# Deeper prefetch of the S0 fetch tiles in the H loop, a new PSUM pair order for MEAN1, and rescheduled weight turns, operand splits and self adds

A Trainium2 kernel in raw Bass, reviewed for correctness before it was run.

## The reference

~~~python
import numpy as np
import jax
import jax.numpy as jnp
def _softmax(x, axis=-1):
    return jax.nn.softmax(x, axis=axis)
def _gelu(x):
    return jax.nn.gelu(x, approximate=True)
def _silu(x):
    return jax.nn.silu(x)
def _sigmoid(x):
    return jax.nn.sigmoid(x)
def _layernorm(x, axis=-1, eps=1e-05):
    m = jnp.mean(x, axis=axis, keepdims=True)
    v = jnp.var(x, axis=axis, keepdims=True)
    return (x - m) / jnp.sqrt(v + eps)
def _scatter_add(tgt, idx, src, axis=0):
    return tgt.at[idx].add(src)
def _segment_sum(src, seg, n):
    return jax.ops.segment_sum(src, seg, n)
kernel_name = 'mk_gnn_resnorm_d2_gnn_r8_790b30'
def setup_inputs(seed: int=0):
    np.random.seed(seed)
    _w = jnp.asarray
    def _rec_inputs():
        import jax
        import jax.numpy as jnp
        _gk = jax.random.key(seed)
        x = -0.0002117 + 1 * jax.random.normal(jax.random.fold_in(_gk, 1), (1250, 1024), jnp.float32)
        src = jax.random.randint(jax.random.fold_in(_gk, 2), (20000,), 0, 1250, jnp.int32)
        dst = jax.random.randint(jax.random.fold_in(_gk, 3), (20000,), 0, 1250, jnp.int32)
        _o = jnp.argsort(dst, stable=True)
        src = src[_o]
        dst = dst[_o]
        return (x, src, dst)
    x, src, dst = _rec_inputs()
    def _L0_gnn_setup():
        import jax, jax.numpy as jnp
        import numpy as np
        N_NODES = 3125
        N_EDGES = 50000
        D = 1024
        def _sage_layer(h, edge_src, edge_dst, deg_inv, W_self, W_neigh, b):
            msg = h[edge_src]
            agg = jax.ops.segment_sum(msg, edge_dst, num_segments=h.shape[0])
            mean = agg * deg_inv[:, None]
            return h @ W_self + mean @ W_neigh + b
        key = jax.random.key(seed)
        ks = jax.random.split(key, 8)
        s = 1.0 / np.sqrt(D)
        return {'x': jax.random.normal(ks[0], (N_NODES, D), dtype=jnp.float32), 'edge_src': jax.random.randint(ks[1], (N_EDGES,), 0, N_NODES, dtype=jnp.int32), 'edge_dst': jax.random.randint(ks[2], (N_EDGES,), 0, N_NODES, dtype=jnp.int32), 'W_self0': jax.random.normal(ks[3], (D, D), dtype=jnp.float32) * s, 'W_neigh0': jax.random.normal(ks[4], (D, D), dtype=jnp.float32) * s, 'b0': jnp.zeros((D,), dtype=jnp.float32), 'W_self1': jax.random.normal(ks[5], (D, D), dtype=jnp.float32) * s, 'W_neigh1': jax.random.normal(ks[6], (D, D), dtype=jnp.float32) * s, 'b1': jnp.zeros((D,), dtype=jnp.float32)}
    _L0_gnn_all = _L0_gnn_setup()
    _L0_gnn_in = {k: v for k, v in _L0_gnn_all.items() if k in ('W_self0', 'W_neigh0', 'b0', 'W_self1', 'W_neigh1', 'b1')}
    del _L0_gnn_all
    def _L1_gnn_setup():
        import jax, jax.numpy as jnp
        import numpy as np
        N = 2500
        E = 40000
        D_IN = 1024
        D_OUT = 1024
        key = jax.random.key(seed)
        k1, k2, k3, k4 = jax.random.split(key, 4)
        x = jax.random.normal(k1, (N, D_IN), dtype=jnp.float32)
        edge_index = jax.random.randint(k2, (2, E), 0, N, dtype=jnp.int64)
        W = jax.random.normal(k3, (D_OUT, D_IN), dtype=jnp.float32) * (1.0 / np.sqrt(D_IN))
        b = jax.random.normal(k4, (D_OUT,), dtype=jnp.float32) * 0.01
        return {'x': x, 'edge_index': edge_index, 'W': W, 'b': b}
    _L1_gnn_all = _L1_gnn_setup()
    _L1_gnn_in = {k: v for k, v in _L1_gnn_all.items() if k in ('W', 'b')}
    del _L1_gnn_all
    return {'x': x, 'src': src, 'dst': dst, 'L0_gnn_W_self0': _L0_gnn_in['W_self0'], 'L0_gnn_W_neigh0': _L0_gnn_in['W_neigh0'], 'L0_gnn_b0': _L0_gnn_in['b0'], 'L0_gnn_W_self1': _L0_gnn_in['W_self1'], 'L0_gnn_W_neigh1': _L0_gnn_in['W_neigh1'], 'L0_gnn_b1': _L0_gnn_in['b1'], 'L1_gnn_W': _L1_gnn_in['W'], 'L1_gnn_b': _L1_gnn_in['b']}
def reference(x, src, dst, L0_gnn_W_self0, L0_gnn_W_neigh0, L0_gnn_b0, L0_gnn_W_self1, L0_gnn_W_neigh1, L0_gnn_b1, L1_gnn_W, L1_gnn_b):
    import jax
    import jax.numpy as jnp
    def _L0_gnn_ref(x, edge_src, edge_dst, W_self0, W_neigh0, b0, W_self1, W_neigh1, b1):
        import jax, jax.numpy as jnp
        import numpy as np
        N_NODES = 3125
        N_EDGES = 50000
        D = 1024
        def _sage_layer(h, edge_src, edge_dst, deg_inv, W_self, W_neigh, b):
            msg = h[edge_src]
            agg = jax.ops.segment_sum(msg, edge_dst, num_segments=h.shape[0])
            mean = agg * deg_inv[:, None]
            return h @ W_self + mean @ W_neigh + b
        N = x.shape[0]
        deg = jax.ops.segment_sum(jnp.ones_like(edge_dst, dtype=x.dtype), edge_dst, num_segments=N)
        deg_inv = 1.0 / jnp.maximum(deg, 1.0)
        h = jax.nn.relu(_sage_layer(x, edge_src, edge_dst, deg_inv, W_self0, W_neigh0, b0))
        out = _sage_layer(h, edge_src, edge_dst, deg_inv, W_self1, W_neigh1, b1)
        return out
    def _L1_gnn_ref(x, edge_index, W, b):
        import jax, jax.numpy as jnp
        import numpy as np
        N = 2500
        E = 40000
        D_IN = 1024
        D_OUT = 1024
        num_nodes = x.shape[0]
        self_idx = jnp.arange(num_nodes, dtype=edge_index.dtype)
        ei = jnp.concatenate([edge_index, jnp.stack([self_idx, self_idx], axis=0)], axis=1)
        row, col = (ei[0], ei[1])
        h = jnp.einsum('nd,od->no', x, W) + b
        deg = jnp.zeros((num_nodes,), dtype=h.dtype).at[row].add(1.0)
        deg_inv_sqrt = deg ** (-0.5)
        norm = deg_inv_sqrt[row] * deg_inv_sqrt[col]
        msg = norm[:, None] * h[col]
        out = jax.ops.segment_sum(msg, row, num_segments=num_nodes)
        return out
    edge_index = jnp.stack([src, dst])
    x = _layernorm(x + _L0_gnn_ref(x, src, dst, L0_gnn_W_self0, L0_gnn_W_neigh0, L0_gnn_b0, L0_gnn_W_self1, L0_gnn_W_neigh1, L0_gnn_b1), axis=-1)
    x = _layernorm(x + _L1_gnn_ref(x, edge_index, L1_gnn_W, L1_gnn_b), axis=-1)
    return x
_drawn_inputs = setup_inputs
def setup_inputs(seed=0):
    import zlib
    import numpy as np
    out = dict(_drawn_inputs(seed))
    spreads = {'L0_gnn_b0': (0.0, 0.1), 'L0_gnn_b1': (0.0, 0.1)}
    factors = {'L1_gnn_b': 6.73}
    for name, (base, spread) in spreads.items():
        noise = np.random.default_rng([zlib.crc32(name.encode()), seed]).standard_normal(out[name].shape)
        drawn = base * np.exp(spread * noise) if base else spread * noise
        out[name] = jnp.asarray(drawn.astype(out[name].dtype))
    for name, factor in factors.items():
        out[name] = (out[name] * factor).astype(out[name].dtype)
    return out
~~~

## The kernel before

This version passed the check below.

Parts that the change does not touch are left out, as marked.

~~~python
from contextlib import ExitStack
import concourse.bass as bass
from concourse import mybir
P = 128
T = 128
EP = 125
BANK = 512
WINDOW = 48
NO_NODE = 4095
SKIP = 1 << 22
KEY_SHIFT = 2048
EPS = 1e-5
F32 = mybir.dt.float32
F32R = mybir.dt.float32r
I32 = mybir.dt.int32
ACT = mybir.ActivationFunctionType
ALU = mybir.AluOpType
AX_X = mybir.AxisListType.X
def build(nc, x, src, dst, w_self0, w_neigh0, b0, w_self1, w_neigh1, b1, w_gcn, b_gcn, out):
    N, D = x.shape
    E = src.shape[0]
    NT = -(-N // T)
    LAST = N - (NT - 1) * T
    KD = D // P
    EC = E // EP
    GROUPS = NT
    RUN = EC // GROUPS
    HALO = RUN + 2 * WINDOW
    PER = NT * T
    PW = 2 * T
    PANEL = PER * PW
    PSIZE = NT * PW
    CELLS = PER * PER
    PAD_E = E + 2 * WINDOW
    KEY_LOAD, PAIR_KEYS = 1000, 8
    WIDE = 4 * T
    assert D == KD * P and E == EC * EP and EC == GROUPS * RUN and PER * KD == NT * D
    assert N < KEY_SHIFT - 1 and SKIP > CELLS and WIDE == BANK and KD == 8 and NT == 10
    CHUNKS = ((0, 2), (2, 4), (6, 2), (8, 2))
    CHUNKS0 = ((0, 4), (4, 4), (8, 2))
    NEEDS = (3, 7, 9, GROUPS)
    LATE_K = (4, 5, 6, 7, 0, 1, 2, 3)
    BLOCK_ORDER = (6, 4, 5, 7, 0, 1, 2, 3)
    N0, S0, GCN = range(3)
    HALF = NT // 2
    KH = KD // 2
    HD = D // 2
    XOP = HALF * KH * 2 * T
    WOP = KH * 2 * HD
    OPS = NT * D
    PRODUCT_BANKS = ((0, 1, 2, 3, 4), (0, 1, 2, 3, 4), (5, 6, 7, 0, 1), (2, 3, 4, 5, 6), (7, 0, 1, 2, 3), (7, 0, 1, 2, 3), (4, 5, 6, 7, 0))
    assert NT == 2 * HALF and KD == 2 * KH and HALF == 5 and XOP + WOP <= OPS and HD == BANK
    with ExitStack() as ctx:
        def sb(name, shape, dt):
            return ctx.enter_context(nc.sbuf_tensor(name, shape, dt))
        def sem(name):
            return ctx.enter_context(nc.semaphore(name))
        def sems(name, n):
            return [sem(f"{name}{i}") for i in range(n)]
        def dram(name, shape, dt=F32):
            return nc.dram_tensor(name, shape, dt, kind="Internal").ap()
        s0t_scr = dram("s0t_scr", [KD, P, PER])
        left_scr = dram("left_scr", [7, P, XOP])
        y_scr = dram("y_scr", [N, D])
# ... lines 65 to 71 left out
        U_AT, WX_AT, R_AT, E_AT, END = (base + n for n in (0, 81920, 163840, 188416, 197120))
# ... lines 73 to 80 left out
        raw = at("raw", [P, 2, D], F32, R_AT)
        xin = at("xin", [P, 2, D], F32, R_AT + 8192)
        panel_tiles = at("panel_tiles", [P, 3 * PER], F32R, R_AT)
        outb = at("outb", [P, 2, D], F32, R_AT + 16384)
# ... lines 85 to 87 left out
        pairs = at("pairs", [P, EC], F32, E_AT + 7808)
        late = at("late", [P, 2, D], F32, E_AT)
        spare = [at(f"spare{i}", [P, D], F32, U_AT + (i + 1) * 4 * OPS - 4 * D) for i in range(2)]
        w = wx[:, 0:KD * 2 * D].rearrange("p (k h d) -> p k h d", k=KD, h=2)
# ... lines 92 to 120 left out
        ps = ctx.enter_context(nc.psum_tensor("ps", [P, 8, BANK], F32))
        u_flat = u[:, :, :, :, :].rearrange("p a t h d -> p (a t h d)")
        raw_slots = [raw[:, 0, :], raw[:, 1, :], outb[:, 0, :], outb[:, 1, :], late[:, 0, :], late[:, 1, :]]
        E_WORDS = GROUPS * HALO
        EDGES_AT, KEYS_AT = 6 * D, 7 * D + BANK
# ... lines 126 to 128 left out
        ZERO_RUN = CELLS // P // 4
# ... lines 130 to 135 left out
        XT_AT = KD * 2 * D
# ... lines 137 to 142 left out
        right_op = [u_flat[:, i * OPS + XOP:i * OPS + XOP + WOP].rearrange("p (k h j) -> p k h j", k=KH, h=2) for i in range(2)]
        blocks = [buf.rearrange("p a (b j) -> p (a b) j", j=HD) for buf in (raw[:, :, :], outb[:, :, :], late[:, :, :], xin[:, :, :])]
        b11, b21, b12, b22 = [[blocks[i] for i in order] for order in ((0, 0), (1, 3), (2, 2), (3, 1))]
        result = [u1, s1]
# ... lines 147 to 154 left out
                 by_pair(left_part(1, 0)), by_pair(left_part(1, 1))]
        rights = [[b11[g], b21[g], t2[g], b11[g], b12[g], b22[g], b21[g]] for g in range(2)]
        def product_bank(g, i, p):
            return (PRODUCT_BANKS[i][p] + g) % 8
        def copied(g, i, p):
            return (bank_copied, HALF * (2 * g + i) + p + 1)
        def summed(g, i, p):
            return (combined, HALF * (5 * g + i - 2) + p + 1)
        def yd_of(t):
            first = OPS + 2 * D * t if t < HALF else 2 * D * (t - HALF)
            return wx[:, first:first + 2 * D].rearrange("p (h d) -> p h d", h=2)
        def quarter(buf, j):
            return buf.rearrange("p a d -> p (a d)")[:, j * BANK:j * BANK + WIDE]
        staged = [quarter(outb[:, :, :], j) for j in range(4)]
        fetched = [quarter(xin[:, :, :], j) for j in range(4)]
        g_out = [buf.rearrange("p (n h j) -> p n h j", h=2, j=T)
                 for buf in (outb[:, 0, :], outb[:, 1, :], raw[:, 0, :], dinv_row[:, :, :].rearrange("p a j -> p (a j)"))]
        def by_tile(ap):
            return ap.rearrange("p (n j) -> p n j", j=T)
        def rows(t):
            return LAST if t == NT - 1 else T
        def pair_bank(i):
            return ps[:, 2 * i:2 * i + 2, :].rearrange("p a b -> p (a b)")
        def acc_pair(q, t):
            if q == N0:
                return t % 2
            if q == GCN:
                return (1, 3, 0)[t % 3]
            return (2 * NT + t) % 3
        def acc_index(q, t):
            return {N0: 0, "MEAN1": NT, GCN: 2 * NT}[q] + t
        edges_pad = sem("edges_pad")
        edges_copied = sem("edges_copied")
        edges_in = sem("edges_in")
        pads_set = sem("pads_set")
        zeros_ready = sem("zeros_ready")
        ident_zero = sem("ident_zero")
        ident_ready = sem("ident_ready")
        ones_ready = sem("ones_ready")
        cleared_in = sem("cleared_in")
        cleared_out = sem("cleared_out")
        diagonal_set = sem("diagonal_set")
        prep = sem("prep")
        bad_ready = sem("bad_ready")
# ... lines 199 to 217 left out
        m2_full = sems("m2_full", 4)
        s0_stored = sems("s0_stored", 4)
        s0_in = sems("s0_in", 4)
        g_stored = sems("g_stored", 4)
        stored = sems("stored", 2)
        res_full = sems("res_full", 2)
        wt_in = sems("wt_in", 2)
        wt_stored = sems("wt_stored", 2)
        block_in = sems("block_in", 4)
        left_hi = sem("left_hi")
# ... lines 228 to 272 left out
        h_free = sem("h_free")
        h_sum = sem("h_sum")
        h_done = sem("h_done")
        pad_zero = sem("pad_zero")
# ... lines 277 to 293 left out
        raw_slot, raw_count, loads = {}, {}, [0] * 6
        for l in (N0, S0, GCN):
            for k in range(KD):
                raw_slot[l, k] = 4 + k % 2 if l == GCN else k % 4
                loads[raw_slot[l, k]] += 1
                raw_count[l, k] = loads[raw_slot[l, k]]
        S0_STEPS = [(c, k) for c in range(3) for k in (LATE_K if c == 2 else range(KD))]
        S0_BLOCKS = [(c, d) for c in range(3) for d in BLOCK_ORDER]
        H_BLOCKS = [(c, d) for c in range(4) for d in range(KD)]
        def s0_bank_free(bank):
            return 2 * KD + BLOCK_ORDER.index(bank) + 1
        def h_bank(m):
            return (4 + m) % 6
        def g_bank(m):
            return (0, 1, 2, 3, 6, 7)[m % 6]
        def node_cols(chunk):
            return min(chunk[1] * T, N - chunk[0] * T)
        def xk_count(i):
            return 16 * (i // 4 + 1 + max(0, i // 4 - 2 * KD // 4 + 1))
        def lines(chunk):
            t0, n = chunk
            return slice(t0 * T, (t0 + n) * T)
        def node_rows(t):
            return slice(t * T, min((t + 1) * T, N))
        def s0_used_by(i):
            return (s0_full, KD * (i // KD + 1)) if i % KD == KD - 1 else (s0_used, (KD - 1) * (i // KD) + i % KD + 1)
        def last_use(k):
            return s0_used_by(2 * KD + LATE_K.index(k))
        def w_row(l, k, h):
            return u_flat[:, (2 * k + h) * D:(2 * k + h + 1) * D] if l == GCN else w[:, k, h, :]
        def u0_part(k, h, d):
# ... lines 325 to 327 left out
        def _(sp):
            def load_x(t):
                if t >= 2:
                    sp.wait_ge(xt_turned, t - 1)
                sp.dma_start(xin[0:rows(t), t % 2, :], x[node_rows(t), :]).then_inc(x_full[t % 2], 16)
            def load_w(l, k):
                slot = raw_slot[l, k]
                sp.dma_start(raw_slots[slot], weights[l][k * P:(k + 1) * P, :]).then_inc(raw_full[slot], 16)
            def load_panels(table, c, where, full):
                t0, n = CHUNKS[c]
                for i in range(n // 2):
                    p = t0 // 2 + i
                    sp.dma_start(where[:, :, i, :].bitcast(F32), table[p * PANEL:(p + 1) * PANEL, :].rearrange(
                        "(k p j) o -> p k (j o)", p=P, j=PW)).then_inc(full[c], 16)
            def load_tile(t):
                sp.dma_start(g_tile[:, t % 2, :, :].bitcast(F32), xt_scr[t, :, :, :]).then_inc(xt_full[t % 2], 16)
            def load_block(g, r, c):
                i = {(0, 0): (0, 0), (1, 0): (1, 3), (0, 1): (2, 2), (1, 1): (3, 1)}[r, c][g]
                weight = (w_neigh1, w_self1)[g]
# ... lines 347 to 359 left out
            def load_chunk_1(c):
# ... lines 361 to 364 left out
                else:
                    sp.wait_ge(h_full, KD * (c - 1))
                    sp.wait_ge(dsum_done, sum(n for _, n in CHUNKS[:c - 1]) // 2)
                for b in range(c + 1):
                    sp.wait_ge(scattered_in[b], 16 * RUN * (NEEDS[b] - (NEEDS[b - 1] if b else 0)))
# ... lines 370 to 383 left out
            for i, (c, k) in enumerate(S0_STEPS):
# ... lines 385 to 389 left out
                if i == 0:
                    sp.wait_ge(acc_full, acc_index(N0, NT - 2) + 1)
                    sp.wait_ge(xt_stored[0], 16 * NT // 2)
                elif i == 2:
                    sp.wait_ge(acc_full, acc_index(N0, NT - 1) + 1)
                    sp.wait_ge(xt_stored[1], 16 * NT // 2)
                elif i >= 4:
# ... lines 397 to 402 left out
                    sp.dma_start(slot.rearrange("p (n j) -> p n j", n=n), xt_scr[t0:t0 + n, :, k, :].rearrange("t p j -> p t j")
                                 ).then_inc(xk_full[i % 4], 16)
                else:
                    for h in range(2):
                        sp.dma_start(by_tile(slot[:, h * n * T:(h + 1) * n * T]), xt_scr[t0:t0 + n, :, k, h * T:(h + 1) * T].rearrange(
                            "t p j -> p t j")).then_inc(xk_full[i % 4], 16)
                if i == 21:
                    load_chunk_1(0)
            sp.wait_ge(m1_full[0], 16)
            load_chunk_1(1)
            sp.wait_ge(xt_turned, NT)
            for m, (c, d) in enumerate(H_BLOCKS):
                for i in [S0_BLOCKS.index((b, d)) for b in {0: (0,), 1: (0, 1), 2: (1,), 3: (2,)}[c]]:
                    sp.wait_ge(s0_stored[i % 4], 16 * (i // 4 + 1))
                if m >= 4:
                    sp.wait_ge(h_sum, m - 3)
                sp.dma_start(fetched[m % 4][:, 0:CHUNKS[c][1] * T], s0t_scr[d, :, lines(CHUNKS[c])]).then_inc(s0_in[m % 4], 16)
                if m in (15, 19):
                    load_chunk_1(2 + m // 17)
                if m == 0:
                    load_block(0, 0, 0)
                    sp.dma_start(bias[:, :], b1.rearrange("(a d) -> a d", a=1).broadcast_to([P, D])).then_inc(bias_full, 16)
                if m == 4:
                    sp.wait_ge(batch_ready, GROUPS)
                    load_block(0, 0, 1)
                if m == 24:
                    for j in range(4):
                        sp.wait_ge(s0_stored[j], 16 * 6)
                    load_block(0, 1, 0)
            sp.wait_ge(h_sum, KD * 4)
            load_block(0, 1, 1)
            for i in range(7):
                store_left(i)
                if i >= 3:
                    sp.wait_ge(right_lo, i + 1)
                    load_block(1, *{3: (0, 0), 4: (0, 1), 5: (1, 0), 6: (1, 1)}[i])
            for i in range(7):
                load_left(i)
                if i == 1:
                    for t in range(3):
                        load_stage(t)
                if i >= 4:
                    for t in {4: (3,), 5: (4, 5), 6: (6, 7)}[i]:
                        sp.wait_ge(self_added, t - 2)
                        load_stage(t)
            for t in range(8, NT):
                sp.wait_ge(self_added, t - 2)
                load_stage(t)
            for t in range(NT):
                if t < 3:
                    sp.wait_ge(right_lo, 11 if t == 0 else 14)
                else:
                    sp.wait_ge(acc_full, acc_index("MEAN1", t - 3) + 1)
                table = adj_in[t // 2 * PANEL:(t // 2 + 1) * PANEL, :].rearrange("(k p j) o -> p k (j o)", p=P, j=PW)
                sp.dma_start(p1_tile[t].bitcast(F32), table[:, :, t % 2 * T:(t % 2 + 1) * T]).then_inc(p1_full[t % 3], 16)
                if t < KD:
                    if t < 2:
                        sp.wait_ge(right_lo, 12)
                    else:
                        sp.wait_ge(wt_stored[t % 2], 16 * (t // 2))
                    sp.dma_start(late[:, t % 2, :], w_gcn[t * P:(t + 1) * P, :]).then_inc(wt_in[t % 2], 16)
            sp.wait_ge(scattered_out, 16 * EC)
            sp.wait_ge(acc_full, acc_index("MEAN1", NT - 2) + 1)
            load_panels(adj_out, 0, m2_panels[0], m2_full)
            sp.wait_ge(stage_sum, NT)
            sp.dma_start(bias[:, :], b_gcn.rearrange("(a d) -> a d", a=1).broadcast_to([P, D])).then_inc(bias_full, 16)
            for s in range(2):
                sp.wait_ge(wt_stored[s], 16 * KD // 2)
            load_w(GCN, 0)
            load_w(GCN, 1)
            sp.wait_ge(acc_full, acc_index("MEAN1", NT - 1) + 1)
            for c in range(1, 4):
                if c == 3:
                    sp.wait_ge(g_full, KD * 2)
                    sp.wait_ge(s_step, NT * 2)
                load_panels(adj_out, c, m2_panels[c], m2_full)
# ... lines 479 to 481 left out
            for t in range(NT):
# ... lines 483 to 487 left out
                if t >= 2:
                    sp.wait_ge(acc_full, acc_index(GCN, t - 2) + 1)
                if t in [t0 for t0, n in CHUNKS[1:]]:
                    c = [t0 for t0, n in CHUNKS].index(t)
                    for j in range(4):
                        sp.wait_ge(g_stored[j], 16 * 2 * (c + 1))
                load_tile(t)
                if t == 1:
# ... lines 496 to 501 left out
                    for s in range(2):
                        sp.wait_ge(stored[s], 16 * NT // 2)
                        sp.dma_start(xin[:, s, :], y_scr[node_rows(s), :]).then_inc(res_full[s], 16)
                if t >= 2:
                    sp.wait_ge(acc_free, acc_index(GCN, t - 2) + 1)
                    sp.dma_start(xin[0:rows(t), t % 2, :], y_scr[node_rows(t), :]).then_inc(res_full[t % 2], 16)
            sp.wait_ge(stored[0], 16 * NT)
            sp.wait_ge(stored[1], 16 * (NT + 1))
# ... lines 510 to 567 left out
        def _(act):
# ... lines 569 to 576 left out
            def split_hi(l, k):
                act.wait_ge(raw_full[raw_slot[l, k]], 16 * raw_count[l, k])
                if l == S0:
                    act.wait_ge(*((w_used, k + 1) if k < KD - 1 else (acc_full, acc_index(N0, NT - 1) + 1)))
                elif l == GCN and k < 5:
                    act.wait_ge(acc_full, acc_index("MEAN1", NT - 1) + 1)
                elif l == GCN and k == 5:
                    act.wait_ge(g_full, 2 * KD)
# ... lines 585 to 589 left out
            def evict_hi(q, t):
                act.wait_ge(acc_full, acc_index(q, t) + 1)
                if t == 6:
                    act.wait_ge(cleared_in, 16 * 4)
# ... lines 594 to 612 left out
            def store_s0(i):
                c, d = S0_BLOCKS[i]
                act.wait_ge(s0_free, i + 1)
                act.dma_start(s0t_scr[d, :, lines(CHUNKS0[c])], staged[i % 4][:, 0:CHUNKS0[c][1] * T]).then_inc(s0_stored[i % 4], 16)
            act.wait_ge(b0c_ready, 1)
            for i, (c, d) in enumerate(S0_BLOCKS):
# ... lines 619 to 621 left out
                if i >= 4:
                    act.wait_ge(s0_stored[i % 4], 16 * (i // 4))
                width = CHUNKS0[c][1] * T
                nc.scalar.activation(staged[i % 4][:, 0:width], ps[:, d, 0:width], ACT.Identity, bias=b0c[:, d:d + 1]).then_inc(s0_free, 1)
                store_s0(i)
            def u1_high(half, t0):
                act.wait_ge(product, HALF * (13 + half))
                act.wait_ge(*summed(0, 6, HALF - 1))
                if t0 > 0:
                    act.wait_ge(self_added, NT - 1 + half)
# ... lines 632 to 661 left out
                    act.wait_ge(dsum_done, NT // 2)
                else:
                    act.wait_ge(left_lo, 7)
                nc.scalar.activation(result[g][:, p, HD:D], ps[:, product_bank(g, 0, p), :], ACT.Copy).then_inc(bank_copied, 1)
            def evict_11(g, p):
                act.wait_ge(product, HALF * (7 * g + 1) + p + 1)
                nc.scalar.activation(result[g][:, p, 0:HD], ps[:, product_bank(g, 0, p), :], ACT.Copy).then_inc(bank_copied, 1)
            for m, (c, d) in enumerate(H_BLOCKS):
                act.wait_ge(h_sum, m + 1)
                t0 = CHUNKS[c][0]
                cell = ht[:, d, t0 * T:t0 * T + node_cols(CHUNKS[c])]
                nc.scalar.activation(cell, cell, ACT.Relu).then_inc(h_done, 1)
                if m == 27:
                    act.wait_ge(dscale_step, 1)
                    nc.scalar.activation(dsqrt[:, :], dsum[:, :], ACT.Sqrt).then_inc(dsqrt_done, 1)
                if m == 28:
                    left_high(0)
                if m == 29:
                    right_high(0)
            for n in range(14):
                g, i = n // 7, n % 7
                if n + 1 < 7:
                    left_high(n + 1)
                for p in range(HALF):
                    if i == 0:
                        keep_first(g, p)
                    elif i == 1:
                        evict_11(g, p)
                    if p == 0 and n + 1 < 14:
                        right_high(n + 1)
                if n == 12:
                    for t0 in (0, HALF):
                        u1_high(0, t0)
# ... lines 695 to 699 left out
            for t in range(NT):
# ... lines 701 to 706 left out
                if 1 <= t <= KD:
                    k = t - 1
                    act.wait_ge(wt_turned, k + 1)
                    nc.scalar.activation(late[:, k % 2, :], pair_bank(3), ACT.Copy).then_inc(wt_copied, 1)
                    act.wait_ge(wt_copied, k + 1)
                    act.dma_start(wt_scr.rearrange("(k p) o -> p k o", p=P)[:, :, k * P:(k + 1) * P],
                                  late[:, k % 2, :].rearrange("p (k o) -> p k o", k=KD)).then_inc(wt_stored[k % 2], 16)
            def store_g(m):
                c, d = H_BLOCKS[m]
                t0, n = CHUNKS[c]
                act.wait_ge(g_hi_done, m + 1)
                act.wait_ge(g_free, m + 1)
                act.dma_start(xt_scr[t0:t0 + n, :, d, :].rearrange("t p j -> p t j"), g_out[m % 4][:, 0:n, :, :].rearrange("p n h j -> p n (h j)")
                              ).then_inc(g_stored[m % 4], 16)
            for m, (c, d) in enumerate(H_BLOCKS):
                act.wait_ge(g_full, m + 1)
                if m == 0:
                    act.wait_ge(acc_free, acc_index("MEAN1", NT - 1) + 1)
                    for s in range(2):
                        act.wait_ge(stored[s], 16 * NT // 2)
# ... lines 727 to 750 left out
        def _(dve):
# ... lines 752 to 813 left out
            def repeats(g):
                STEPS = 9
# ... lines 816 to 836 left out
            def evict_lo(q, t):
                dve.wait_ge(u_hi_done, t + 1)
                nc.vector.tensor_tensor(u[:, :, t, 1, :], pair_bank(acc_pair(q, t)).rearrange("p (a j) -> p a j", a=2),
                                        u[:, :, t, 0, :].bitcast(F32), ALU.subtract).then_inc(acc_free, 1)
            def newton(root, value, spare, step, done):
                dve.wait_ge(step, done)
# ... lines 843 to 850 left out
            def half_stats(s, n):
                nc.vector.bn_stats(stats[:, s, n, :], outb[:, s, n * BANK:(n + 1) * BANK]).then_inc(stats_done, 1)
            def norm(t, n, width):
                s = t % 2
                one = slice(s, s + 1)
# ... lines 856 to 949 left out
            def after_product(g, i, p):
# ... lines 951 to 956 left out
                elif i == 3:
                    dve.wait_ge(*summed(g, 2, p))
                    dve.wait_ge(right_lo, 7 * g + 3)
                    dve.wait_ge(right_sum, 4 * g + 4)
                    nc.vector.tensor_tensor(c21, bank, c12, ALU.add).then_inc(combined, 1)
                elif i == 4:
                    dve.wait_ge(*summed(g, 3, p))
                    if g == 0:
                        dve.wait_ge(left_lo, 5)
# ... lines 966 to 970 left out
                elif i == 6:
                    if g == 1:
                        dve.wait_ge(self_added, HALF + p + 1)
                    nc.vector.tensor_tensor(c21, c21, bank, ALU.subtract).then_inc(combined, 1)
            def stage_bias(t):
                dve.wait_ge(stage_in[t % 3], 16 * (t // 3 + 1))
                if t == 0:
                    dve.wait_ge(bias_full, 16)
                nc.vector.tensor_tensor(stage[t % 3], stage[t % 3], bias[:, :], ALU.add).then_inc(stage_sum, 1)
            def add_self(t):
                dve.wait_ge(stage_sum, t + 1)
                if t < HALF:
                    dve.wait_ge(*summed(1, 3, t))
                    dve.wait_ge(*copied(1, 1, t))
                else:
                    dve.wait_ge(*summed(1, 4, t - HALF))
                nc.vector.tensor_tensor(s1[:, t, :], s1[:, t, :], stage[t % 3], ALU.add).then_inc(self_added, 1)
            def u1_low(half, t0):
                dve.wait_ge(u1_hi_done, 2 * half + t0 // HALF + 1)
                nc.vector.tensor_tensor(u[:, half, t0:t0 + HALF, 1, :], u1[:, t0:t0 + HALF, half * HD:(half + 1) * HD],
                                        u[:, half, t0:t0 + HALF, 0, :].bitcast(F32), ALU.subtract).then_inc(u1_lo_done, 1)
            for m, (c, d) in enumerate(H_BLOCKS):
                t0, n = CHUNKS[c]
                width = node_cols(CHUNKS[c])
                row = dinv_row[:, c % 2, 0:width]
                if d == 0:
                    dve.wait_ge(deg_full, c + 1)
                    if c >= 2:
                        dve.wait_ge(dcol_full, c - 1)
                    nc.vector.tensor_scalar(row, ps[:, 6 + c % 2, 0:width], 1.0, None, ALU.max).then_inc(deg_read, 1)
                    dve.wait_ge(deg_read, c + 1)
                    nc.vector.reciprocal(row, row).then_inc(dinv_row_done, 1)
                    dve.wait_ge(dinv_row_done, c + 1)
                cell = ht[:, d, t0 * T:t0 * T + width]
                dve.wait_ge(h_full, m + 1)
                if m == 0:
                    nc.vector.memset(ht[:, :, N:PER], 0.0).then_inc(pad_zero, 1)
                nc.vector.tensor_tensor(cell, ps[:, h_bank(m), 0:width], row, ALU.mult).then_inc(h_free, 1)
                dve.wait_ge(h_free, m + 1)
                dve.wait_ge(s0_in[m % 4], 16 * (m // 4 + 1))
                nc.vector.tensor_tensor(cell, cell, fetched[m % 4][:, 0:width], ALU.add).then_inc(h_sum, 1)
                if 1 <= d <= n // 2:
                    done = t0 // 2 + d
                    nc.vector.tensor_reduce(dpart[:, :], m1_panels[c][:, :, d - 1, :].bitcast(F32), AX_X, ALU.add).then_inc(dsum_part, 1)
                    dve.wait_ge(dsum_part, done)
                    nc.vector.tensor_tensor(dsum[:, :], dsum[:, :], dpart[:, :], ALU.add).then_inc(dsum_done, 1)
                    dve.wait_ge(dsum_done, done)
                    if done == NT // 2:
                        nc.vector.tensor_scalar(dsum[:, :], dsum[:, :], 1.0, None, ALU.add).then_inc(dscale_step, 1)
                if d == 5:
                    dve.wait_ge(dcol_full, c + 1)
                    nc.vector.tensor_copy(dinv[:, t0:t0 + n], ps[:, 6 + c % 2, 0:n]).then_inc(dcol_read, 1)
                if m == 26:
                    right_sums(0, 0)
                elif m == 29:
                    left_low(0)
                elif m == 30:
                    right_low(0)
            dve.wait_ge(pad_zero, 1)
            for n in range(14):
                g, i = n // 7, n % 7
                if n < 6:
                    left_low(n + 1)
                for p in range(HALF):
                    if i >= 2:
                        after_product(g, i, p)
                    if p == 0 and n < 13:
                        right_low(n + 1)
                    if n == 0 and p == 1:
                        for j in range(3):
                            left_sums(j)
                        right_sums(0, 1)
                    elif (n, p) == (1, 1):
                        right_sums(0, 2)
                    elif (n, p) == (1, 2):
                        right_sums(0, 3)
                        dve.wait_ge(dsqrt_done, 1)
                        nc.vector.reciprocal(dscale[:, :], dsqrt[:, :]).then_inc(dscale_step, 1)
                        newton(dscale[:, :], dsum[:, :], dsqrt[:, :], dscale_step, 2)
# ... lines 1050 to 1059 left out
                    elif (n, p) == (9, 1):
                        stage_bias(0)
                    elif (n, p) in ((9, 2), (9, 3)):
                        stage_bias(p - 1)
                    elif n == 10 and p >= 2:
                        add_self(p - 2)
                    elif n == 11 and p in (1, 2):
                        stage_bias(p + 2)
                        add_self(p + 2)
                    elif n == 11 and p == 3:
                        stage_bias(5)
                    elif n == 12 and p in (1, 2, 3):
                        if p > 1:
                            stage_bias(p + 4)
                        add_self(p + 4)
                    elif n == 13 and p < 2:
                        stage_bias(p + 8)
                        add_self(p + 8)
                    elif n == 13 and p >= 3:
                        u1_low(0, (p - 3) * HALF)
            for t0 in (0, HALF):
                u1_low(1, t0)
            for t in range(NT):
                s = t % 2
                z = outb[:, s, :]
                dve.wait_ge(acc_full, acc_index("MEAN1", t) + 1)
                if t >= 2:
                    dve.wait_ge(stored[s], 16 * (t // 2))
                else:
                    dve.wait_ge(right_lo, 14)
                if t < HALF:
                    dve.wait_ge(*summed(1, 5, t))
                else:
                    dve.wait_ge(*summed(1, 6, t - HALF))
                nc.vector.scalar_tensor_tensor(z, pair_bank(acc_pair("MEAN1", t))[:, :], dinv[:, t:t + 1], s1[:, t, :],
                                               ALU.mult, ALU.add).then_inc(acc_free, 1)
                dve.wait_ge(acc_free, acc_index("MEAN1", t) + 1)
                for n in range(2):
                    half_stats(s, n)
# ... lines 1099 to 1103 left out
            def scale_step(c, k):
                t0, n = CHUNKS[c]
                total = sacc[:, 0:n * T].rearrange("p (n j) -> p n j", j=PW)
                panels = m2_panels[c][:, k, :, :].bitcast(F32)
# ... lines 1108 to 1115 left out
            def scale_done(c):
                t0, n = CHUNKS[c]
                dve.wait_ge(scol_full, c + 1)
                nc.vector.tensor_tensor(sfac[:, t0:t0 + n], ps[:, 4, t0:t0 + n], dscale[:, t0:t0 + n], ALU.mult
# ... lines 1120 to 1138 left out
            for t in range(NT):
# ... lines 1140 to 1152 left out
                if t < NT - 1:
                    dve.wait_ge(acc_full, acc_index(GCN, t) + 1)
                    nc.vector.scalar_tensor_tensor(z, pair_bank(acc_pair(GCN, t))[:, :], dscale[:, t:t + 1], rest,
                                                   ALU.mult, ALU.add).then_inc(acc_free, 1)
                    dve.wait_ge(acc_free, acc_index(GCN, t) + 1)
                    for n in range(2):
                        half_stats(s, n)
# ... lines 1160 to 1170 left out
        def _(pe):
            def turn_tile(t):
# ... lines 1173 to 1175 left out
                for k in range(KD):
                    ins = nc.tensor.transpose(ps[:, 4 + k // 4, k % 4 * T:(k % 4 + 1) * T], xin[:, t % 2, k * P:(k + 1) * P], ident[:, :])
                ins.then_inc(xt_turned, 1)
            def turn_weights(c):
                pe.wait_ge(wt_in[c % 2], 16 * (c // 2 + 1))
                if c == 0:
                    pe.wait_ge(*summed(1, 6, 2))
                else:
                    pe.wait_ge(wt_copied, c)
                for k in range(KD):
                    ins = nc.tensor.transpose(pair_bank(3)[:, k * P:(k + 1) * P], late[:, c % 2, k * P:(k + 1) * P], ident[:, :])
                ins.then_inc(wt_turned, 1)
            def pair_free(q, t):
                if q == N0 and t < 2:
                    return
                if q == "MEAN1" and t < 3:
                    pe.wait_ge(*summed(1, 6, 0 if t == 0 else HALF - 1))
                elif q == GCN and t < 3:
                    pe.wait_ge(g_free, 28 + 2 * t)
                elif q == N0:
                    pe.wait_ge(acc_free, acc_index(q, t - 2) + 1)
                else:
                    pe.wait_ge(acc_free, acc_index(q, t - 3) + 1)
            def linear(q, t):
                if q == N0:
                    pe.wait_ge(xt_hi_done, t + 1)
                else:
                    pe.wait_ge(xt_full[t % 2], 16 * (t // 2 + 1))
                left_tile = xs if q == N0 else g_tile
                pair_free(q, t)
                acc = pair_bank(acc_pair(q, t))
                high = [[(k, 0, 0), (k, 1, 0)] for k in range(KD)]
# ... lines 1208 to 1238 left out
            def self_turned():
                for i, (c, k) in enumerate(S0_STEPS):
# ... lines 1241 to 1253 left out
                    for j, d in enumerate(BLOCK_ORDER):
                        if first and c > 0:
                            pe.wait_ge(s0_free, KD * (c - 1) + j + 1)
                        elif first and d < 4:
                            pe.wait_ge(acc_free, acc_index(N0, 8 + d // 2) + 1)
                        for left, right in ((0, 0), (0, 1), (1, 0)):
                            ins = nc.tensor.matmul(block_of[d], w[:, k, left, d * P:(d + 1) * P], where[right],
# ... lines 1261 to 1298 left out
            def product_bank_free(g, i, p):
                if i == 0 and g == 0:
                    pe.wait_ge(h_free, 27 + p)
                elif i == 0 and p < 3:
                    pe.wait_ge(*summed(0, 5, p + 2))
                elif i == 0:
                    pe.wait_ge(*summed(0, 6, p - 3))
                elif i == 1:
                    pe.wait_ge(*copied(g, 0, p))
# ... lines 1308 to 1310 left out
                elif i == 2 and p < 3:
                    pe.wait_ge(*summed(0, 6, p + 2))
                elif i == 2:
                    pe.wait_ge(*copied(g, 1, p - 3))
                elif i == 3 and p < 3:
                    pe.wait_ge(*copied(g, 1, p + 2))
                elif i == 3:
                    pe.wait_ge(*summed(g, 2, p - 3))
                elif i == 4 and p < 3:
                    pe.wait_ge(*summed(g, 2, p + 2))
                elif i == 4:
                    pe.wait_ge(*summed(g, 3, p - 3))
                elif i == 5:
                    pe.wait_ge(*summed(g, 4, p))
                elif p < 3:
                    pe.wait_ge(*summed(g, 3, p + 2))
                else:
                    pe.wait_ge(*summed(g, 5, p - 3))
            def products(g):
                for i in range(7):
# ... lines 1331 to 1366 left out
            def gather(exact):
                for c, (t0, n) in enumerate(CHUNKS):
# ... lines 1369 to 1379 left out
                    if c == 0:
                        pe.wait_ge(acc_free, acc_index("MEAN1", 8) + 1)
                        pe.wait_ge(wt_copied, KD)
                        for k in range(NT):
# ... lines 1384 to 1392 left out
                    if c == 0:
                        pe.wait_ge(acc_free, acc_index("MEAN1", 9) + 1)
                    for i in range(n):
                        ins = nc.tensor.matmul(ps[:, 4, t0 + i:t0 + i + 1], sacc[:, i * T:(i + 1) * T], ones_nt[:, 0:1],
# ... lines 1397 to 1424 left out
_INS = ["x", "src", "dst", "L0_gnn_W_self0", "L0_gnn_W_neigh0", "L0_gnn_b0", "L0_gnn_W_self1", "L0_gnn_W_neigh1", "L0_gnn_b1",
        "L1_gnn_W", "L1_gnn_b"]
def kernel(**inputs):
# ... lines 1428 to 1433 left out
    for name in _INS:
        a = _np.ascontiguousarray(inputs[name])
        arrays[f"in_{name}"] = a
        args.append(nc.dram_tensor(f"in_{name}", a.shape, _mybir.dt.from_np(a.dtype), kind="ExternalInput").ap())
    shape = inputs["x"].shape
    args.append(nc.dram_tensor("out", shape, _mybir.dt.float32, kind="ExternalOutput").ap())
# ... lines 1440 to 1443 left out
~~~

## The change

The change takes stalls out of the passage from the H loop to the products and on to the MEAN1 loop. For the two-tile chunks 2 and 3 the fetch buffer in `xin` is cut into eight half-width slots, so SP can fetch up to eight blocks ahead of the vector engine. MEAN1 takes its PSUM pairs in an order that follows the release of the product banks, so its first tiles can start before the last product is combined. The GCN weight loads, `right_sums(0, 0)`, the first operand splits and the last self adds move to points where their inputs are already available.

~~~diff
--- before.py
+++ after.py
@@ -40,8 +40,9 @@
     CHUNKS0 = ((0, 4), (4, 4), (8, 2))
     NEEDS = (3, 7, 9, GROUPS)
     LATE_K = (4, 5, 6, 7, 0, 1, 2, 3)
     BLOCK_ORDER = (6, 4, 5, 7, 0, 1, 2, 3)
+    MEAN1_PAIRS = (1, 2, 0, 1, 2, 0, 1, 2, 0, 2)
     N0, S0, GCN = range(3)
     HALF = NT // 2
     KH = KD // 2
     HD = D // 2
@@ -166,8 +167,9 @@
         def quarter(buf, j):
             return buf.rearrange("p a d -> p (a d)")[:, j * BANK:j * BANK + WIDE]
         staged = [quarter(outb[:, :, :], j) for j in range(4)]
         fetched = [quarter(xin[:, :, :], j) for j in range(4)]
+        fetched_half = [xin[:, :, :].rearrange("p a d -> p (a d)")[:, j * 2 * T:(j + 1) * 2 * T] for j in range(8)]
         g_out = [buf.rearrange("p (n h j) -> p n h j", h=2, j=T)
                  for buf in (outb[:, 0, :], outb[:, 1, :], raw[:, 0, :], dinv_row[:, :, :].rearrange("p a j -> p (a j)"))]
         def by_tile(ap):
             return ap.rearrange("p (n j) -> p n j", j=T)
@@ -179,9 +181,9 @@
             if q == N0:
                 return t % 2
             if q == GCN:
                 return (1, 3, 0)[t % 3]
-            return (2 * NT + t) % 3
+            return MEAN1_PAIRS[t]
         def acc_index(q, t):
             return {N0: 0, "MEAN1": NT, GCN: 2 * NT}[q] + t
         edges_pad = sem("edges_pad")
         edges_copied = sem("edges_copied")
@@ -305,8 +307,12 @@
         def h_bank(m):
             return (4 + m) % 6
         def g_bank(m):
             return (0, 1, 2, 3, 6, 7)[m % 6]
+        def fetch_slot(m):
+            return fetched[m % 4] if m < 2 * KD else fetched_half[m % 8]
+        def fetch_free(m):
+            return m - 3 if m < 2 * KD else 2 * KD - 3 + m % 8 // 2 if m < 3 * KD else m - 7
         def node_cols(chunk):
             return min(chunk[1] * T, N - chunk[0] * T)
         def xk_count(i):
             return 16 * (i // 4 + 1 + max(0, i // 4 - 2 * KD // 4 + 1))
@@ -414,22 +420,21 @@
             for m, (c, d) in enumerate(H_BLOCKS):
                 for i in [S0_BLOCKS.index((b, d)) for b in {0: (0,), 1: (0, 1), 2: (1,), 3: (2,)}[c]]:
                     sp.wait_ge(s0_stored[i % 4], 16 * (i // 4 + 1))
                 if m >= 4:
-                    sp.wait_ge(h_sum, m - 3)
-                sp.dma_start(fetched[m % 4][:, 0:CHUNKS[c][1] * T], s0t_scr[d, :, lines(CHUNKS[c])]).then_inc(s0_in[m % 4], 16)
-                if m in (15, 19):
+                    sp.wait_ge(h_sum, fetch_free(m))
+                sp.dma_start(fetch_slot(m)[:, 0:CHUNKS[c][1] * T], s0t_scr[d, :, lines(CHUNKS[c])]).then_inc(s0_in[m % 4], 16)
+                if m in (15, 23):
                     load_chunk_1(2 + m // 17)
                 if m == 0:
                     load_block(0, 0, 0)
                     sp.dma_start(bias[:, :], b1.rearrange("(a d) -> a d", a=1).broadcast_to([P, D])).then_inc(bias_full, 16)
                 if m == 4:
                     sp.wait_ge(batch_ready, GROUPS)
                     load_block(0, 0, 1)
-                if m == 24:
-                    for j in range(4):
-                        sp.wait_ge(s0_stored[j], 16 * 6)
-                    load_block(0, 1, 0)
+            for j in range(4):
+                sp.wait_ge(s0_stored[j], 16 * 6)
+            load_block(0, 1, 0)
             sp.wait_ge(h_sum, KD * 4)
             load_block(0, 1, 1)
             for i in range(7):
                 store_left(i)
@@ -454,14 +459,15 @@
                 else:
                     sp.wait_ge(acc_full, acc_index("MEAN1", t - 3) + 1)
                 table = adj_in[t // 2 * PANEL:(t // 2 + 1) * PANEL, :].rearrange("(k p j) o -> p k (j o)", p=P, j=PW)
                 sp.dma_start(p1_tile[t].bitcast(F32), table[:, :, t % 2 * T:(t % 2 + 1) * T]).then_inc(p1_full[t % 3], 16)
-                if t < KD:
+                if t < 2 or t >= 4:
+                    k = t if t < 2 else t - 2
                     if t < 2:
                         sp.wait_ge(right_lo, 12)
                     else:
-                        sp.wait_ge(wt_stored[t % 2], 16 * (t // 2))
-                    sp.dma_start(late[:, t % 2, :], w_gcn[t * P:(t + 1) * P, :]).then_inc(wt_in[t % 2], 16)
+                        sp.wait_ge(wt_stored[k % 2], 16 * (k // 2))
+                    sp.dma_start(late[:, k % 2, :], w_gcn[k * P:(k + 1) * P, :]).then_inc(wt_in[k % 2], 16)
             sp.wait_ge(scattered_out, 16 * EC)
             sp.wait_ge(acc_full, acc_index("MEAN1", NT - 2) + 1)
             load_panels(adj_out, 0, m2_panels[0], m2_full)
             sp.wait_ge(stage_sum, NT)
@@ -673,11 +679,9 @@
                 nc.scalar.activation(cell, cell, ACT.Relu).then_inc(h_done, 1)
                 if m == 27:
                     act.wait_ge(dscale_step, 1)
                     nc.scalar.activation(dsqrt[:, :], dsum[:, :], ACT.Sqrt).then_inc(dsqrt_done, 1)
-                if m == 28:
                     left_high(0)
-                if m == 29:
                     right_high(0)
             for n in range(14):
                 g, i = n // 7, n % 7
                 if n + 1 < 7:
@@ -1007,9 +1011,9 @@
                     nc.vector.memset(ht[:, :, N:PER], 0.0).then_inc(pad_zero, 1)
                 nc.vector.tensor_tensor(cell, ps[:, h_bank(m), 0:width], row, ALU.mult).then_inc(h_free, 1)
                 dve.wait_ge(h_free, m + 1)
                 dve.wait_ge(s0_in[m % 4], 16 * (m // 4 + 1))
-                nc.vector.tensor_tensor(cell, cell, fetched[m % 4][:, 0:width], ALU.add).then_inc(h_sum, 1)
+                nc.vector.tensor_tensor(cell, cell, fetch_slot(m)[:, 0:width], ALU.add).then_inc(h_sum, 1)
                 if 1 <= d <= n // 2:
                     done = t0 // 2 + d
                     nc.vector.tensor_reduce(dpart[:, :], m1_panels[c][:, :, d - 1, :].bitcast(F32), AX_X, ALU.add).then_inc(dsum_part, 1)
                     dve.wait_ge(dsum_part, done)
@@ -1019,19 +1023,23 @@
                         nc.vector.tensor_scalar(dsum[:, :], dsum[:, :], 1.0, None, ALU.add).then_inc(dscale_step, 1)
                 if d == 5:
                     dve.wait_ge(dcol_full, c + 1)
                     nc.vector.tensor_copy(dinv[:, t0:t0 + n], ps[:, 6 + c % 2, 0:n]).then_inc(dcol_read, 1)
-                if m == 26:
+                if m == 14:
                     right_sums(0, 0)
-                elif m == 29:
+                elif m == 27:
                     left_low(0)
-                elif m == 30:
                     right_low(0)
             dve.wait_ge(pad_zero, 1)
             for n in range(14):
                 g, i = n // 7, n % 7
                 if n < 6:
                     left_low(n + 1)
+                if n == 13:
+                    for t in (8, 9):
+                        stage_bias(t)
+                        add_self(t)
+                        u1_low(0, (t - 8) * HALF)
                 for p in range(HALF):
                     if i >= 2:
                         after_product(g, i, p)
                     if p == 0 and n < 13:
@@ -1071,13 +1079,8 @@
                     elif n == 12 and p in (1, 2, 3):
                         if p > 1:
                             stage_bias(p + 4)
                         add_self(p + 4)
-                    elif n == 13 and p < 2:
-                        stage_bias(p + 8)
-                        add_self(p + 8)
-                    elif n == 13 and p >= 3:
-                        u1_low(0, (p - 3) * HALF)
             for t0 in (0, HALF):
                 u1_low(1, t0)
             for t in range(NT):
                 s = t % 2
@@ -1188,9 +1191,11 @@
             def pair_free(q, t):
                 if q == N0 and t < 2:
                     return
                 if q == "MEAN1" and t < 3:
-                    pe.wait_ge(*summed(1, 6, 0 if t == 0 else HALF - 1))
+                    pe.wait_ge(*(summed(1, 5, 3), summed(1, 6, 0), summed(1, 6, HALF - 1))[t])
+                elif q == "MEAN1":
+                    pe.wait_ge(acc_free, acc_index(q, 7 if t == NT - 1 else t - 3) + 1)
                 elif q == GCN and t < 3:
                     pe.wait_ge(g_free, 28 + 2 * t)
                 elif q == N0:
                     pe.wait_ge(acc_free, acc_index(q, t - 2) + 1)
~~~

## The check

The check is the build for the chip, then a run in the instruction-level simulator with its race detector on. The run must end, and the outputs must be finite and agree with the reference within bounds. The ways it can end:

A. it passes
B. a data race: two accesses to the same memory (SBUF, PSUM or DRAM) that nothing orders, a PSUM bank conflict among them
C. a semaphore race: a wait that different increments can meet, or an increment or clear that is not ordered with a wait and can change what the wait sees
D. deadlock or hang: instructions wait on each other for ever, whether the build finds the cycle, the simulator stops, or the run times out
E. NaN or inf turns up in an output or on the way
F. wrong values: finite, but they differ from the reference by more than the check allows
G. a read of memory that was never written or still holds another tile's data, or an access out of bounds
H. the build refuses the kernel: no space, an operand or instruction that the hardware rules do not allow, or a check of the builder such as low-precision accumulation
I. the chip stops the program with an error

## The review, before the run

**MEAN1 banks.** For g=1, product 5 uses banks 0–4 and product 6 uses banks 5, 6, 7, 0, 1.
- t=0 takes banks 2 and 3, last read at `summed(1, 5, 3)`.
- t=1 takes banks 4 and 5, free at `summed(1, 6, 0)`.
- t=2 takes banks 0 and 1, free at `summed(1, 6, HALF - 1)`.
- Tiles 3–8 reuse the pair of t-3. Tile 9 reuses pair 2 from tile 7, which matches `7 if t == NT - 1`.
- `gather` waits for tile 8 before the low banks and for tile 9 before bank 4. Tile 9 still sits in banks 4 and 5, so this holds.

**Weight turns.** k runs 0, 1, then 2–7 at t=4–9. `wt_stored[k % 2] >= 16 * (k // 2)` is the release of the same `late` half. Load k needs only `acc_full` of tile k-1 and the store of k-2. No cycle appears with turns that follow the means.

**n == 13 on DVE.** `stage_bias(8)` and `stage_bias(9)` need `self_added` of 6 and 7, and 8 is reached in n=12. `add_self(8)` gives 9, which releases ACT's `u1_high(0, HALF)`. `u1_high(0, 0)` needs `product >= 65`, complete after n=12. Operand slot 0 is dead by then, since n=13 uses slot 1. No deadlock.

**m == 27 splits.** Blocks d=0–3 of chunk 3 are the last readers of half 0 of `u`, and `h_sum >= 28` follows `h_full >= 28`. `dscale_step` is raised at m=25. ACT's `left_high(0)` and `right_high(0)` therefore feed DVE's `left_low(0)` and `right_low(0)` without a cycle. The bodies of these helpers are not shown.

**right_sums(0, 0) at m=14.** It appears to need only the blocks loaded at m=0 and m=4. The load of block (1, 0) after the loop keeps its `s0_stored` waits. `load_chunk_1(3)` at m=23 follows `h_sum >= 16`, the same threshold as before at m=19.

**Fetch bytes.** Chunks 2 and 3 are 256 words wide and fit a half slot.
- m=16 and 17 overlap `fetched[0]`, last read by m=12, and wait for 13. m=22 and 23 wait for 16.
- From m=24 the wait is m-7, the release of slot m-8.
- Overwriting a slot before it is read is excluded.

**Fetch semaphores: the least trusted place.** There are now eight slots, but `s0_in = sems("s0_in", 4)` is unchanged. The DMA still ends in `.then_inc(s0_in[m % 4], 16)`, and DVE still waits with `dve.wait_ge(s0_in[m % 4], 16 * (m // 4 + 1))`.

Before the change, m+4 was issued only after `h_sum >= m + 1`. DVE had by then waited for fetch m, so one DMA per semaphore was outstanding.

Now take m=16 and m=20, both on `s0_in[0]`. Fetches 0, 4, 8 and 12 leave it at 64. SP issues m=16 after `h_sum >= 13` and m=20 after `h_sum >= 15`. Neither threshold says that fetch 16 has landed, and the `s0_stored` waits concern older stores.

Both DMAs can be outstanding while DVE waits for 80. That 80 can come from fetch 16, from fetch 20, or from a mix of their engines' increments. DVE may then add a half slot whose fetch has not landed.

The pairs 17/21, 18/22 and 19/23 repeat this. So does 20/24, because m=24 needs only `h_sum >= 17`.

Issue order on SP does not close the gap. The Trainium skill's DMA page says completion is not FIFO per issuing engine, and that two in-flight DMAs on one semaphore can satisfy the first one's wait early. The rest of the visible kernel keeps one semaphore per in-flight slot or waits for the full total. A run whose DMAs happen to finish in order would give right numbers, but a race detector should object to the wait.

**Numerics.** Operations and summation orders are essentially unchanged.

A 0.14, B 0.07, C 0.70, D 0.05, E 0.005, F 0.015, G 0.01, H 0.005, I 0.005

Forecast: C

## The result

The version failed with a semaphore race.

~~~text
SemaphoreRace: DVE (I-3256) waits for semaphore $160 s0_in1 >= 64, which can be met by SP (I-234) (incremented it to 64) and also by SP (I-254) (incremented it to 80): on hardware the wait may pass after either.
~~~

## The repair

A later version passed the same check. Against the failing version:

~~~diff
--- before.py
+++ after.py
@@ -213,19 +213,19 @@
         x_full = sems("x_full", 2)
         raw_full = sems("raw_full", 6)
         xt_stored = sems("xt_stored", 2)
         xk_full = sems("xk_full", 4)
         xt_full = sems("xt_full", 2)
         m1_full = sems("m1_full", 4)
         p1_full = sems("p1_full", 3)
         m2_full = sems("m2_full", 4)
         s0_stored = sems("s0_stored", 4)
-        s0_in = sems("s0_in", 4)
+        s0_in = sems("s0_in", 8)
         g_stored = sems("g_stored", 4)
         stored = sems("stored", 2)
         res_full = sems("res_full", 2)
         wt_in = sems("wt_in", 2)
         wt_stored = sems("wt_stored", 2)
         block_in = sems("block_in", 4)
         left_hi = sem("left_hi")
         left_lo = sem("left_lo")
         left_sum = sem("left_sum")
@@ -416,19 +416,19 @@
                     load_chunk_1(0)
             sp.wait_ge(m1_full[0], 16)
             load_chunk_1(1)
             sp.wait_ge(xt_turned, NT)
             for m, (c, d) in enumerate(H_BLOCKS):
                 for i in [S0_BLOCKS.index((b, d)) for b in {0: (0,), 1: (0, 1), 2: (1,), 3: (2,)}[c]]:
                     sp.wait_ge(s0_stored[i % 4], 16 * (i // 4 + 1))
                 if m >= 4:
                     sp.wait_ge(h_sum, fetch_free(m))
-                sp.dma_start(fetch_slot(m)[:, 0:CHUNKS[c][1] * T], s0t_scr[d, :, lines(CHUNKS[c])]).then_inc(s0_in[m % 4], 16)
+                sp.dma_start(fetch_slot(m)[:, 0:CHUNKS[c][1] * T], s0t_scr[d, :, lines(CHUNKS[c])]).then_inc(s0_in[m % 8], 16)
                 if m in (15, 23):
                     load_chunk_1(2 + m // 17)
                 if m == 0:
                     load_block(0, 0, 0)
                     sp.dma_start(bias[:, :], b1.rearrange("(a d) -> a d", a=1).broadcast_to([P, D])).then_inc(bias_full, 16)
                 if m == 4:
                     sp.wait_ge(batch_ready, GROUPS)
                     load_block(0, 0, 1)
             for j in range(4):
@@ -1005,19 +1005,19 @@
                     dve.wait_ge(deg_read, c + 1)
                     nc.vector.reciprocal(row, row).then_inc(dinv_row_done, 1)
                     dve.wait_ge(dinv_row_done, c + 1)
                 cell = ht[:, d, t0 * T:t0 * T + width]
                 dve.wait_ge(h_full, m + 1)
                 if m == 0:
                     nc.vector.memset(ht[:, :, N:PER], 0.0).then_inc(pad_zero, 1)
                 nc.vector.tensor_tensor(cell, ps[:, h_bank(m), 0:width], row, ALU.mult).then_inc(h_free, 1)
                 dve.wait_ge(h_free, m + 1)
-                dve.wait_ge(s0_in[m % 4], 16 * (m // 4 + 1))
+                dve.wait_ge(s0_in[m % 8], 16 * (m // 8 + 1))
                 nc.vector.tensor_tensor(cell, cell, fetch_slot(m)[:, 0:width], ALU.add).then_inc(h_sum, 1)
                 if 1 <= d <= n // 2:
                     done = t0 // 2 + d
                     nc.vector.tensor_reduce(dpart[:, :], m1_panels[c][:, :, d - 1, :].bitcast(F32), AX_X, ALU.add).then_inc(dsum_part, 1)
                     dve.wait_ge(dsum_part, done)
                     nc.vector.tensor_tensor(dsum[:, :], dsum[:, :], dpart[:, :], ALU.add).then_inc(dsum_done, 1)
                     dve.wait_ge(dsum_done, done)
                     if done == NT // 2:
                         nc.vector.tensor_scalar(dsum[:, :], dsum[:, :], 1.0, None, ALU.add).then_inc(dscale_step, 1)
~~~

## Which parts matter

Each of these was run through the same check:

- only the part of the repair at lines 222 to 222 (from `s0_in = sems("s0_in", 4)`) of the failing version: failed with a semaphore race, as before
- only the part of the repair at lines 425 to 425 (from `sp.dma_start(fetch_slot(m)[:, 0:CHUNKS[c][1] * T], s0t_scr[d, :, lines`) of the failing version: was refused by the build ("IndexError: list index out of range /   line 1445, in kernel: build(nc, *args) /   line 333, in build: @block.sync")
- only the part of the repair at lines 1014 to 1014 (from `dve.wait_ge(s0_in[m % 4], 16 * (m // 4 + 1))`) of the failing version: was refused by the build ("IndexError: list index out of range /   line 1445, in kernel: build(nc, *args) /   line 754, in build: @block.vector")
- the repair without its part at lines 222 to 222 (from `s0_in = sems("s0_in", 4)`) of the failing version: was refused by the build ("IndexError: list index out of range /   line 1445, in kernel: build(nc, *args) /   line 333, in build: @block.sync")
- the repair without its part at lines 425 to 425 (from `sp.dma_start(fetch_slot(m)[:, 0:CHUNKS[c][1] * T], s0t_scr[d, :, lines`) of the failing version: deadlocked ("DeadlockException: Deadlock detected! / simulate(): machine quiescent with 54 timeline(s) still parked — deadlock: /   core 0 I-11065: parked on SemWait { wait: SyncWait { sync_type: semaphore, id: 96, ant_name: Some("barrier_Pool_Activation_PE_DVE_SP_gather"), wait_mode: sem_ge_imm, wait_value: Some(4), wait_reg: None }, receive_overhead_ns: 8 }")
- the repair without its part at lines 1014 to 1014 (from `dve.wait_ge(s0_in[m % 4], 16 * (m // 4 + 1))`) of the failing version: deadlocked ("DeadlockException: Deadlock detected! / simulate(): machine quiescent with 54 timeline(s) still parked — deadlock: /   core 0 I-11065: parked on SemWait { wait: SyncWait { sync_type: semaphore, id: 96, ant_name: Some("barrier_Pool_Activation_PE_DVE_SP_gather"), wait_mode: sem_ge_imm, wait_value: Some(4), wait_reg: None }, receive_overhead_ns: 8 }")

## Why

From m=16 on, the change raises the fetch depth in the H loop from four to as many as eight without adding semaphores. The slots come from `fetched_half`, and the early issue from `fetch_free`. The DMA still ends in `.then_inc(s0_in[m % 4], 16)`, and DVE still waits with `dve.wait_ge(s0_in[m % 4], 16 * (m // 4 + 1))`.

The tool's numbers fix the trip. A wait for 64 on `s0_in1` needs `m % 4 == 1` and `m // 4 == 3`, so it is the wait of m=13. Fetches 1, 5, 9 and 13 take that semaphore to 16, 32, 48 and 64, and fetch 17 takes it to 80. I-234 is therefore fetch 13 and I-254 is fetch 17.

For m=17, `fetch_free` gives 16 - 3 + (17 % 8) // 2 = 13. `h_sum >= 13` says that DVE has finished m=0 to 12. It does not say that DVE has passed the wait of m=13, which would need 14. Fetches 13 and 17 can both be outstanding while DVE waits for 64, and increments of either can supply the count. In the old code fetch 17 waited for `h_sum, m - 3`, which is 14, so the next DMA on a semaphore always followed the wait on the previous one.

Fetch 16 is safe: it needs 13 and has 13. Fetch 17 is the first that falls short. Fetches 18 to 23 have 14, 14, 15, 15, 16, 16 against a needed 15 to 20. From m=24 the threshold is m - 7 where m - 3 is needed. The tool reported one pair; the others follow by arithmetic only.

The repair makes `s0_in` eight semaphores, increments `s0_in[m % 8]` and waits for `16 * (m // 8 + 1)`. Fetch m+8 is now the next user of a semaphore, and it must follow `h_sum >= m + 1`. For fetches 8 to 15 the threshold is their index less 3, which is ample. Fetch 16 has 13 and needs 9; fetch 23 has 16 and needs 16. From 24 on, m - 7 is exactly what is needed. This is a cure: the ordering now exists, and the depth of eight is kept.

The three lines belong together, as the part runs show.
- Eight semaphores alone leave the same race, since the index still runs modulo 4.
- Either index change without the new count is an IndexError.
- Without the changed increment, DVE at m=4 waits for `s0_in[4]`, which no DMA increments. That run deadlocked.
- Without the changed wait, SP issues fetch 4 on `s0_in[4]` and later reaches fetch 8, which needs `h_sum >= 5`. DVE's wait at m=4 comes before its fifth `h_sum` increment and asks `s0_in[0]` for 32, which only fetch 8 can supply. Each waits for the other. That run deadlocked.

The printed deadlock line names only a barrier, so these two explanations are read from the code.

The MEAN1 pair order, the weight turns, the moved splits and self adds, and the moved block load have nothing to do with the failure. They stay unchanged in the passing version. The evidence does not show whether the failing run's numbers were wrong.

## On a chip

Yes, it could do harm on a chip: DVE could pass the wait of m=13 before fetch 13 has landed, and add words left in `fetched[1]` by fetch 9. This rests on the Trainium skill's DMA page, which says that two in-flight DMAs sharing one semaphore can let the earlier one's wait pass too soon, with stale data observed on trn2. No chip run of this kernel is shown.

## The review in hindsight

The review was right in letter and mechanism. The deciding step was to set the eight slots against the unchanged `s0_in = sems("s0_in", 4)`, and then to compare the new issue threshold with DVE's progress.

Its list of pairs has a real gap. It starts at 16/20 and continues with 17/21, 18/22 and 19/23, but the reported pair is 13/17; 14/18 and 15/19 are missing as well. The review had the number in hand: "m=16 and 17 overlap `fetched[0]`, last read by m=12, and wait for 13." There it checked the bytes only.

It also stated the rule that was needed: "m+4 was issued only after `h_sum >= m + 1`". Applied to m=13, that asks 14 of fetch 17, which has 13. The shortfall begins where full slots give way to half slots, one trip into the new scheme, while the list considered only pairs in which both fetches use half slots.

## What to carry to other kernels

When a prefetch is made deeper, check whether the number of completion semaphores has grown with the slots, together with the index in both the increment and the wait, and the count in the wait. For each DMA, compute whether its issue condition proves that the consumer has already passed the wait for the previous DMA on that semaphore. Where slots and semaphores do not match one to one, a free slot need not prove this, and the order of issue is no substitute. Check the trips where the old slot scheme hands over to the new one, because a shortfall can begin there.
